# A change to a kernel

A Trainium2 kernel in raw Bass. Each change is traced through the code before it is run; then its result is given, and at the end why.

## The inputs

From the reference program:

~~~python
kernel_name = 'mk_adaln_d1_jaxref_r4_e0b12a'
_drawn_inputs = setup_inputs
def setup_inputs(seed: int=0):
    np.random.seed(seed)
    _w = jnp.asarray
    def _L0_attn_setup():
        import jax, jax.numpy as jnp
        import numpy as np
        key = jax.random.key(seed)
        k1, k2, k3 = jax.random.split(key, 3)
        N, S, D = (8, 512, 256)
        x = jax.random.normal(k1, (N, S, D), dtype=jnp.float32)
        std = np.sqrt(2.0 / D).astype(np.float32)
        w_lhs = jax.random.normal(k2, (1, 1, D), dtype=jnp.float32) * std
        w_rhs = jax.random.normal(k3, (1, 1, D), dtype=jnp.float32) * std
        return {'x': x, 'w_lhs': w_lhs, 'w_rhs': w_rhs}
    _L0_attn_in = _L0_attn_setup()
    def _L0_ffn_setup():
        import jax, jax.numpy as jnp
        import numpy as np
        HIDDEN = 256
        INTER = 1024
        key = jax.random.key(seed)
        k1, k2, k3, k4, k5 = jax.random.split(key, 5)
        hidden_states = jax.random.normal(k1, (4, 512, HIDDEN), dtype=jnp.float32)
        W1 = jax.random.normal(k2, (HIDDEN, INTER), dtype=jnp.float32) * (1.0 / np.sqrt(HIDDEN))
        b1 = jax.random.normal(k3, (INTER,), dtype=jnp.float32) * 0.02
        W2 = jax.random.normal(k4, (INTER, HIDDEN), dtype=jnp.float32) * (1.0 / np.sqrt(INTER))
        b2 = jax.random.normal(k5, (HIDDEN,), dtype=jnp.float32) * 0.02
        return {'hidden_states': hidden_states, 'W1': W1, 'b1': b1, 'W2': W2, 'b2': b2}
    _L0_ffn_in = _L0_ffn_setup()
    _L0_c = _w((lambda *s: np.random.randn(*s).astype(np.float32) * 0.05)(8, 256))
    _L0_wmod = _w((lambda *s: np.random.randn(*s).astype(np.float32) * 0.05)(256, 6 * 256) * 256 ** (-0.5))
    _d = {'L0_attn_x': _L0_attn_in['x'], 'L0_attn_w_lhs': _L0_attn_in['w_lhs'], 'L0_attn_w_rhs': _L0_attn_in['w_rhs'], 'L0_ffn_W1': _L0_ffn_in['W1'], 'L0_ffn_b1': _L0_ffn_in['b1'], 'L0_ffn_W2': _L0_ffn_in['W2'], 'L0_ffn_b2': _L0_ffn_in['b2'], 'L0_c': _L0_c, 'L0_wmod': _L0_wmod}
    _x0 = _d['L0_attn_x']
    _d['L0_attn_x'] = jax.random.normal(jax.random.fold_in(jax.random.key(seed), 1), (8, 1024, 256), dtype=_x0.dtype)
    del _x0
    return _d
def setup_inputs(seed=0):
    import zlib
    import numpy as np
    out = dict(_drawn_inputs(seed))
    spreads = {}
    factors = {'L0_attn_w_lhs': 8.0, 'L0_attn_w_rhs': 8.0, 'L0_ffn_b1': 8.0, 'L0_ffn_b2': 8.0}
    for name, (base, spread) in spreads.items():
        noise = np.random.default_rng([zlib.crc32(name.encode()), seed]).standard_normal(out[name].shape)
        drawn = base * np.exp(spread * noise) if base else spread * noise
        out[name] = jnp.asarray(drawn.astype(out[name].dtype))
    for name, factor in factors.items():
        out[name] = (out[name] * factor).astype(out[name].dtype)
    return out
~~~

## The kernel

This version passes the check below. Parts that the changes do not touch are left out, as marked.

~~~python
from contextlib import ExitStack
import concourse.bass as bass
from concourse import mybir
F32 = mybir.dt.float32
F32R = mybir.dt.float32r
ALU = mybir.AluOpType
ACT = mybir.ActivationFunctionType
AX = mybir.AxisListType
P = 128
EPS = 1e-5
BEFORE_STEPS = {
    "pe": """
        MA.0+ T0.0+ MF.1+ MF.0+ T0.1+ SA.0+
    """,
    "act": """
        MA.0+ T0.0+ T0.1+
    """,
    "dve": """
        L1.0+ SI.0+ L1.1+ N0.0+ N0.1+ T0.0+ T0.1+
    """,
    "pool": """
        L1.0+ N0.0+ L1.1+ N0.1+
    """,
    "sp": """
    """,
}
FIRST_STEPS = {
    "pe": """
        SC.0 MF.2 MF.3 SC.1 SC.2 MD.0 SC.3 SC.4 SC.5 SC.6 SC.7 MB.0 MB.1 AV.0 AV.1 AV.2 AV.3 WR.0 AV.4 AV.5
        AV.6 AV.7
    """,
    "act": """
        WS.0 L1.0+ EX.0 EX.1 TH.0+ EX.2 EX.3 EX.4 TH.1+ EX.5 EX.6 EX.7 MC.0 T2.0
    """,
    "dve": """
        SC.0 MF.0 L1.0+ SC.1 GA.0 SC.2 BH.0+ SC.3 SC.4 SC.5 SC.6 SC.7 SB.0 SB.1 L1.1+ SB.2 SB.3 AV.0 BH.1+
        SB.4 AV.1 TH.0+ AV.2 AV.3 XG.0 SB.5 SB.6 B2.0 SB.7 XG.1 AV.4 TH.1+ AV.5 AV.6 T2.0 AV.7 VO.0
    """,
    "pool": """
        L1.0+ N1.0+ WS.0 XC.0 XC.1 L1.1+ N1.1+ XC.2 XC.3 L2.0 N2.0 L2.1
    """,
    "sp": """
        GB.0 AM.0 SH.0+ XT.1+ RH.0+ SH.1+ RH.1+ S2.0 X0.0+ R2.0
    """,
}
SECOND_STEPS = {
    "pe": """
        F.0- SC.0 SC.1 F.1- SC.2 SC.3 F.2- G.0- G.1- SC.4 MB.0 F.3- SC.5 F.4- SC.6 SC.7 G.2- F.5- G.3- F.6-
        G.4- F.7- MB.1 G.5- F.8- G.6- AV.0 G.7- F.9- F.10- AV.1 AV.2 F.11- F.12- G.8- AV.3 AV.4 G.9- AV.5
        G.10- F.13- F.14- G.11- F.15- G.12- G.13- AV.6 G.14- G.15- AV.7
    """,
    "act": """
# ... lines 53 to 70 left out
STEPS = {
# ... lines 72 to 95 left out
LAST_STEPS = {
# ... lines 97 to 118 left out
AFTER_STEPS = {
# ... lines 120 to 136 left out
class Phase:
    def __init__(self, orders, which, turn_base):
        suffixes = {"-": "prev", "+": "next"}
        self.steps = {}
        for engine, order in orders.items():
            self.steps[engine] = []
            for step in order.split():
                if suffixes.get(step[-1], "this") in which:
                    kind, number = step.rstrip("+-").split(".")
                    self.steps[engine].append((kind, int(number)))
        self.has = which
        self.turn_base = turn_base
        self.turns = [step for step in self.steps["dve"] if step[0] in ("TH", "T2")]
    def turn(self, b, kind, n):
        return self.turn_base(b) + self.turns.index((kind, n))
def phases(NB):
    made = {}
    def add(name, which, turn_base, steps):
        made[name] = Phase(steps, which, turn_base)
        return len(made[name].turns)
    add("before", {"next"}, lambda b: 0, BEFORE_STEPS)
    n1 = add("first", {"this", "next"}, lambda b: 0, FIRST_STEPS)
    nm = add("second", {"prev", "this", "next"}, lambda b: n1, SECOND_STEPS)
    add("middle", {"prev", "this", "next"}, lambda b: b * nm + (n1 - nm), STEPS)
    nl = add("last", {"prev", "this"}, lambda b: n1 + (NB - 2) * nm, LAST_STEPS)
    add("after", {"prev"}, lambda b: n1 + (NB - 2) * nm + nl, AFTER_STEPS)
    return made
def block_kernel(nc, x, w_lhs, w_rhs, W1, b1, W2, b2, cT, wmod, out):
    NB, ROWS, D = x.shape
    FF = W1.shape[1]
    T = ROWS // P
    DK = D // P
    FT = FF // P
    HR = ROWS // 2
    HT = T // 2
    QP = 32
    Q = P // QP
    RING = 3
    VW = D + 2
    assert T == 8 and DK == 2 and FT == 8 and HR == 512 and NB >= 4
    NF = 2 * FT
    first_col = [P * j for j in range(T)]
    first_col[3], first_col[7] = 2 * P, 6 * P
    PH = phases(NB)
    x_rows = x.rearrange("b (h t p) d -> b h p t d", p=P, h=2)
    out_rows = out.rearrange("b (h t p) d -> b h p t d", p=P, h=2)
    mod_rows = nc.dram_tensor("mod_rows", [NB, 4, D], F32, kind="Internal").ap()
    score_blocks = nc.dram_tensor("score_blocks", [2, P, Q * 2 * P], F32, kind="Internal").ap()
    block_rows = nc.dram_tensor("block_rows", [P, D * HT], F32, kind="Internal").ap()
    with ExitStack() as ctx:
        sb = lambda name, shape, dt=F32: ctx.enter_context(nc.sbuf_tensor(name, shape, dt))
        psum = lambda name, shape: ctx.enter_context(nc.psum_tensor(name, shape, F32))
        sem = lambda name: ctx.enter_context(nc.semaphore(name))
        ident = sb("ident", [P, P])
# ... lines 191 to 197 left out
        S = sb("S", [P, T, ROWS])
        with nc.sbuf_tensor("W1_sb", [P, DK, FF], F32) as W1_sb, nc.sbuf_tensor("W2_sb", [P, FT, D], F32) as W2_sb:
            pass
        with nc.sbuf_tensor("stage", [P, 2, Q, HT, 2, QP], F32) as stage, nc.sbuf_tensor("between", [P, 2, T, P], F32), \
                nc.sbuf_tensor("lower", [P, 2, Q, HT, 2, QP], F32) as lower:
            pass
        Phi, Plo = sb("Phi", [P, RING, T, P], F32R), sb("Plo", [P, RING, T, P], F32R)
        with nc.sbuf_tensor("L_first", [P, DK, ROWS], F32) as L_first, nc.sbuf_tensor("R_first", [P, DK, ROWS], F32) as R_first:
# ... lines 206 to 208 left out
        with nc.sbuf_tensor("V_unsplit", [P, T, 2 * VW], F32) as V_unsplit:
            V_first = V_unsplit[:, :, VW:2 * VW]
        V = sb("V", [P, T, 2 * VW], F32R)
        x_cur = sb("x_cur", [P, T, D])
        x_mlp = sb("x_mlp", [P, T, D])
        ln_v, ln_t = sb("ln_v", [P, HT, D]), sb("ln_t", [P, HT, D])
        blocks = sb("blocks", [P, DK * Q * HT * QP])
        by_chunk = blocks[:].rearrange("p (q k t r) -> p k t q r", q=Q, t=HT, r=QP)
        by_feature = blocks[:].rearrange("p (i k t r) -> p k t i r", i=Q, t=HT, r=QP)
        featT = sb("featT", [P, DK, HR])
# ... lines 219 to 225 left out
        row_max, left_max = sb("row_max", [P, T]), sb("left_max", [P, HT])
# ... lines 227 to 238 left out
        by_batch = hid[0:NB * 4 * DK, 0, 384:384 + P]
        score = [psum("score0", [P, ROWS]), psum("score1", [P, ROWS])]
        col = [psum("col0", [P, HR]), psum("col1", [P, HR])]
        acc = psum("acc", [P, 2, 2, D])
        mod_a_ps = score[1][:, 0:2 * DK * NB]
        mod_b_ps = acc[:, 0, 0, 0:4 * DK * NB]
        by_batch_ps = acc[0:NB * 4 * DK, 1, 0, 0:P]
        max_ps = score[1]
        featT_ps = [[col[0][:], col[1][:]], [score[1][:, 0:HR], score[1][:, HR:ROWS]]]
        av_ps = [score[0][:, 0:VW], score[0][:, HR:HR + VW]]
        c_in, scale_in, bias_in = sem("c_in"), sem("scale_in"), sem("bias_in")
        wmod_a_in, wmod_b_in, w_in = sem("wmod_a_in"), sem("wmod_b_in"), sem("w_in")
        mods_stored = sem("mods_stored")
        ln1_in = sem("ln1_in")
        x_in = [sem("x_in0"), sem("x_in1")]
        attn_mod_in, gb_b2_in, gb_in = sem("attn_mod_in"), sem("gb_b2_in"), sem("gb_in")
        stored = [sem("stored0"), sem("stored1")]
        passed = sem("passed")
        const_ready, pool_const = sem("const_ready"), sem("pool_const")
        silu_step, sig_step = sem("silu_step"), sem("sig_step")
        modT_mm, mod_mm, mod_step = sem("modT_mm"), sem("mod_mm"), sem("mod_step")
        row_cols_ready = sem("row_cols_ready")
        modT_ready, mods_ready = sem("modT_ready"), sem("mods_ready")
        w_hi_ready, w_ready = sem("w_hi_ready"), sem("w_ready")
        scores_done, scores_read = sem("scores_done"), sem("scores_read")
        max_done, left_done, max_ready = sem("max_done"), sem("left_done"), sem("max_ready")
        stage_done, stage_stored, scores_turned = sem("stage_done"), sem("stage_stored"), sem("scores_turned")
        sub_done, exp_done, phi_done, plo_done = sem("sub_done"), sem("exp_done"), sem("phi_done"), sem("plo_done")
        v_first = [sem("v_first0"), sem("v_first1")]
        featT_done, l_ready, r_ready = sem("featT_done"), sem("l_ready"), sem("r_ready")
        blocks_done, blocks_stored, turned, feat_mod = sem("blocks_done"), sem("blocks_stored"), sem("turned"), sem("feat_mod")
        mod_l_ready, mod_r_ready = sem("mod_l_ready"), sem("mod_r_ready")
        av_done, av_read, inv_ready = sem("av_done"), sem("av_read"), sem("inv_ready")
        av_scaled, x2_stats, x2_mv = sem("av_scaled"), sem("x2_stats"), sem("x2_mv")
        xc_done, xg_done = sem("xc_done"), sem("xg_done")
        ln1_stats, ln1_mv, ln1_eps, ln1_rstd, ln1_done = sem("ln1_stats"), sem("ln1_mv"), sem("ln1_eps"), sem("ln1_rstd"), sem("ln1_done")
        ln2_eps, ln2_rstd, ln2_done = sem("ln2_eps"), sem("ln2_rstd"), sem("ln2_done")
        v_ln, v_hi, v_done = sem("v_ln"), sem("v_hi"), sem("v_done")
# ... lines 277 to 281 left out
        def wait(eng, semaphore, value):
            if not (isinstance(value, int) and value <= 0):
                eng.wait_ge(semaphore, value)
        def wait_apart(eng, semaphore, value):
            eng.wait_ge(semaphore, value)
            eng.sem_inc(passed, 1)
        def over_batches(eng, part):
            part(-1, PH["before"])
            part(0, PH["first"])
            part(1, PH["second"])
            with eng.Fori(2, NB - 1) as b:
                part(b, PH["middle"])
            part(NB - 1, PH["last"])
            part(NB, PH["after"])
        block = ctx.enter_context(nc.Block())
        @block.sync
        def _(sp):
# ... lines 299 to 309 left out
            sp.dma_start(W1_sb[:], W1.rearrange("(k p) n -> p k n", p=P)).then_inc(w_in, 16)
            sp.dma_start(W2_sb[:], W2.rearrange("(i p) d -> p i d", p=P)).then_inc(w_in, 16)
            sp.dma_start(ln_t[:], x_rows[1, 0]).then_inc(ln1_in, 16)
            sp.wait_ge(mods_ready, 1)
            sp.dma_start(mod_rows.rearrange("b a (k c) -> (b a k) c", c=P), by_batch).then_inc(mods_stored, 16)
            sp.wait_ge(mods_stored, 16)
            def store_blocks(turn):
                sp.wait_ge(blocks_done, turn + 1)
                sp.dma_start(block_rows, blocks[:]).then_inc(blocks_stored, 16)
            def load_turned(turn):
                sp.wait_ge(blocks_stored, 16 * turn + 16)
                for q in range(Q):
                    cols = slice(q * DK * P, (q + 1) * DK * P)
                    sp.dma_start(blocks[q * QP:(q + 1) * QP, :].rearrange("a (i f) -> a i f", i=Q),
                                 block_rows[:, cols].rearrange("(i a) f -> a i f", a=QP)).then_inc(turned, 16)
            def part(b, ph):
                f = b - 1
                for kind, n in ph.steps["sp"]:
                    if kind == "AM":
                        wait(sp, av_read, T * b)
                        sp.dma_start(attn_mod[:].rearrange("p a d -> p (a d)"),
                                     mod_rows[b, 0:2, :].rearrange("a d -> (a d)").partition_broadcast(P)).then_inc(attn_mod_in, 16)
                    elif kind == "GA":
                        sp.dma_start(gb_all[:], mod_rows[f, 2, :].partition_broadcast(P)).then_inc(gb_in, 16)
                    elif kind == "GB":
                        sp.dma_start(gb_b2[:], mod_rows[b, 3, :].partition_broadcast(P)).then_inc(gb_b2_in, 16)
                    elif kind == "S2":
                        store_blocks(ph.turn(b, "T2", n))
                    elif kind == "R2":
                        load_turned(ph.turn(b, "T2", n))
                    elif kind == "SH":
                        store_blocks(ph.turn(b, "TH", n))
                    elif kind == "RH":
                        load_turned(ph.turn(b, "TH", n))
                    elif kind == "SW":
                        sp.wait_ge(stage_done, HT * (b - 1) + 2 * n + 2)
                        sp.dma_start(score_blocks[n], stage[:, n].rearrange("p u v t r -> p (u v t r)")).then_inc(stage_stored, 16)
                    elif kind == "SR":
                        sp.wait_ge(stage_stored, 16 * (2 * b + n - 1))
                        for u in range(Q):
                            sp.dma_start(lower[u * QP:(u + 1) * QP, n].rearrange("a u v t r -> a u (v t r)"),
                                         score_blocks[n][:, u * 2 * P:(u + 1) * 2 * P].rearrange("(u a) f -> a u f", a=QP)).then_inc(scores_turned, 16)
                    elif kind == "XT":
                        sp.wait_ge(blocks_done, ph.turn(b, "TH", 0) + 1 if n == 1 else ph.turn(b, "T2", 1) + 1)
                        sp.dma_start(ln_t[:], x_rows[b + 1, n]).then_inc(ln1_in, 16)
                    elif kind == "X1":
                        sp.wait_ge(xg_done, T // 2 * b)
                        sp.dma_start(x_cur[:, HT:T, :], x_rows[b, 1]).then_inc(x_in[1], 16)
                    elif kind == "X0":
                        sp.wait_ge(xg_done, T // 2 * b + 2)
                        sp.dma_start(x_cur[:, 0:HT, :], x_rows[b + 1, 0]).then_inc(x_in[0], 16)
                    elif kind == "O0":
                        sp.wait_ge(out_done, 4 * f + 2)
                        sp.dma_start(out_rows[f, 0], x_mlp[:, 0:HT, :]).then_inc(stored[0], 16)
                    elif kind == "O1":
                        sp.wait_ge(out_done, 4 * f + 3 + n)
                        sp.dma_start(out_rows[f, 1][:, 2 * n:2 * n + 2, :],
                                     x_mlp[:, HT + 2 * n:HT + 2 * n + 2, :]).then_inc(stored[1], 16)
            part(0, PH["first"])
            part(1, PH["second"])
# ... lines 370 to 376 left out
        def _(pe):
            def wmod_part(kk, m, start, width):
                staged, at = (wmod_a, m * D) if m < 2 else (wmod_b, (m - 2) * D)
                return staged[:, kk, at + start:at + start + width]
            def keep_busy(count):
                for _ in range(count):
                    nc.tensor.matmul(score[0][:, 0:P], ident[:], ident[:], start=True, stop=True)
            def modulation_by_feature(part, modT, spare):
                for k in range(DK):
                    for kk in range(DK):
                        last = nc.tensor.matmul(modT[:, k * NB:(k + 1) * NB], wmod_part(kk, part, k * P, P), siluT[:, kk, :],
                                                start=(kk == 0), stop=(kk == DK - 1))
                    keep_busy(spare)
                return last
            def part(b, ph):
                f = b - 1
                def second_layer(i):
# ... lines 394 to 399 left out
                    for tiles in [range(HT)] if it < FT - 1 else [range(0, 2), range(2, HT)]:
# ... lines 401 to 409 left out
                        if tiles[-1] == 1:
                            last.then_inc(acc_first_done, 1)
                    last.then_inc(acc_done, 1)
                for kind, n in ph.steps["pe"]:
                    if kind == "SC":
# ... lines 415 to 422 left out
                        elif n == 1:
                            pe.wait_ge(sub_done, T * b)
                        else:
                            pe.wait_ge(scores_read, T * b + n - 1)
                        at = first_col[n]
                        left = 0 if n < HT or ph is PH["first"] else HR
# ... lines 429 to 444 left out
                        for i in range(left // P, at // P):
                            if i == at // P - 1:
                                pe.wait_ge(scores_read, T * b + i + 1)
                            last = nc.tensor.transpose(score[n % 2][:, i * P:(i + 1) * P], S[:, i, n * P:(n + 1) * P], ident[:])
                        last.then_inc(scores_done, 1)
                    elif kind == "F":
                        half, it = n // FT, n % FT
# ... lines 452 to 455 left out
                        for kk in range(DK):
                            nc.tensor.matmul(col[n % 2][:], W1hi[:, kk, tile], h2hi[:, kk, cols], start=(kk == 0), stop=False)
                            nc.tensor.matmul(col[n % 2][:], W1hi[:, kk, tile], h2lo[:, kk, cols], start=False, stop=False)
                            last = nc.tensor.matmul(col[n % 2][:], W1lo[:, kk, tile], h2hi[:, kk, cols], start=False, stop=(kk == DK - 1))
                        last.then_inc(col_done, 1)
                    elif kind == "G":
                        second_layer(n)
                    elif kind == "MA":
# ... lines 464 to 467 left out
                        for at, m in enumerate((1, 0)):
                            last = modulation_by_feature(m, mod_a_ps[:, at * DK * NB:(at + 1) * DK * NB], 1)
                        last.then_inc(modT_mm, 1)
                        keep_busy(2)
                    elif kind == "T0":
# ... lines 473 to 475 left out
                        for kk in range(DK):
                            for t in range(HT):
                                last = nc.tensor.transpose(featT_ps[n][kk][:, t * P:(t + 1) * P], V_first[:, n * HT + t, kk * P:(kk + 1) * P], ident[:])
                            last.then_inc(featT_done, 1)
                    elif kind == "SA":
                        pe.wait_ge(l_ready, DK)
# ... lines 482 to 484 left out
                    elif kind == "MF":
                        pe.wait_ge(wmod_b_in, 16)
                        last = modulation_by_feature((4, 3, 2, 5)[n], mod_b_ps[:, n * DK * NB:(n + 1) * DK * NB], 1 if ph is PH["before"] else 0)
                        if n == 3:
                            last.then_inc(modT_mm, 1)
                    elif kind == "MD":
                        pe.wait_ge(row_cols_ready, 1)
                        nc.tensor.transpose(by_batch_ps, row_cols, ident[:]).then_inc(mod_mm, 1)
                    elif kind == "WR":
                        pe.wait_ge(w_ready, 2)
                    elif kind == "MB":
                        if ph is PH["first"] or n == 1:
                            pe.wait_ge(scores_read, T * b + T)
                        else:
                            pe.wait_ge(scores_read, T * b + HT)
                        if ph is not PH["first"] and n == 1:
                            pe.wait_ge(max_ready, b)
                        for j in range(n * HT, (n + 1) * HT):
                            last = nc.tensor.transpose(max_ps[:, j * P:(j + 1) * P], row_max[:, j:j + 1].broadcast_to([P, P]), ident[:])
                        last.then_inc(max_done, 1)
                    elif kind == "AV":
                        if n >= 2:
                            pe.wait_ge(av_read, T * b + n - 1)
                        slot, o = n % RING, av_ps[n % 2]
                        if ph is PH["first"]:
                            pe.wait_ge(exp_done, n + 1)
                            for t in range(T):
                                last = nc.tensor.matmul(o, S[:, t, n * P:(n + 1) * P], V_first[:, t, :], start=(t == 0), stop=(t == T - 1))
                            last.then_inc(av_done, 1)
                            continue
                        pe.wait_ge(phi_done, T * (b - 1) + n + 1)
                        if n == 0:
                            pe.wait_ge(v_done, 2 * b)
                        for t in range(T):
                            nc.tensor.matmul(o, Phi[:, slot, t, :], V[:, t, 0:VW], start=(t == 0), stop=False)
                            nc.tensor.matmul(o[:, 0:D], Phi[:, slot, t, :], V[:, t, VW:VW + D], start=False, stop=False)
                        pe.wait_ge(plo_done, T * (b - 1) + n + 1)
                        for t in range(T):
                            last = nc.tensor.matmul(o, Plo[:, slot, t, :], V[:, t, VW:2 * VW], start=False, stop=(t == T - 1))
                        last.then_inc(av_done, 1)
            over_batches(pe, part)
        @block.scalar
        def _(act):
            act.wait_ge(c_in, 16)
            nc.scalar.activation(sig, cT_sb, ACT.Exp, scale=-1.0).then_inc(sig_step, 1)
            act.sem_inc(col_read, 2)
            def part(b, ph):
                f = b - 1
                for kind, n in ph.steps["act"]:
                    if kind == "F":
                        act.wait_ge(col_done, NF * f + n + 1)
                        if n >= 2:
                            act.wait_ge(hid_lo_done, NF * f + n - 1)
                        nc.scalar.activation(hid[:, n % 2, :], col[n % 2][:], ACT.Relu, bias=b1T[:, n % FT:n % FT + 1]).then_inc(col_read, 1)
                        act.wait_ge(col_read, NF * f + n + 3)
                        if n >= RING:
                            act.wait_ge(acc_done, NF * f + n - RING + 1)
                        nc.scalar.activation(hid_hi[:, n % RING, :], hid[:, n % 2, :], ACT.Copy).then_inc(hid_hi_done, 1)
                    elif kind in ("TH", "T2"):
                        mod = mod_a if kind == "TH" else mod_b
                        if kind == "TH":
                            act.wait_ge(mod_a_ready, b + 1)
                        else:
                            act.wait_ge(mod_b_ready, (b if n == 0 else f) + 1)
                        turn, cols = ph.turn(b, kind, n), slice(n * HR, (n + 1) * HR)
                        act.wait_ge(turned, 16 * Q * turn + 16 * Q)
                        for kk in range(DK):
                            wait(act, feat_done, DK * turn + kk - 1)
                            nc.scalar.activation(featT[:, kk, :].rearrange("p (t i r) -> p t i r", t=HT, r=QP), by_feature[:, kk], ACT.Identity,
                                                 scale=mod[:, kk:kk + 1], bias=mod[:, DK + kk:DK + kk + 1]).then_inc(feat_mod, 1)
                            act.wait_ge(feat_mod, DK * turn + kk + 1)
                            if kind == "TH":
                                if n == 0 and kk == 0:
                                    act.wait_ge(scores_done, T * b + T)
                                nc.scalar.activation(Lhi[:, kk, cols], featT[:, kk, :], ACT.Copy, scale=wl[:, kk:kk + 1])
                                nc.scalar.activation(Rhi[:, kk, cols], featT[:, kk, :], ACT.Copy, scale=wr[:, kk:kk + 1]).then_inc(feat_hi, 1)
                            else:
                                nc.scalar.activation(h2hi[:, kk, cols], featT[:, kk, :], ACT.Copy).then_inc(feat_hi, 1)
                    elif kind == "WS":
                        act.wait_ge(bias_in, 32)
# ... lines 565 to 569 left out
                    elif kind == "MA":
                        act.wait_ge(modT_mm, 1)
                        modT = mod_a_ps.rearrange("p (n b) -> p b n", b=NB)
                        nc.scalar.activation(mod_cols[:, :, 0:DK], modT[:, :, 0:DK], ACT.Identity, bias=1.0).then_inc(modT_ready, 1)
                        nc.scalar.activation(mod_cols[:, :, DK:2 * DK], modT[:, :, DK:2 * DK], ACT.Copy).then_inc(modT_ready, 1)
                        act.wait_ge(modT_ready, 2)
                        act.wait_ge(scale_in, 32)
                        for kk in range(DK):
                            nc.scalar.activation(mod_l[:, kk::DK], mod_cols[:, 0, kk:2 * DK:DK], ACT.Copy, scale=wl[:, kk:kk + 1]).then_inc(mod_l_ready, 1)
                    elif kind == "T0":
                        cols = slice(n * HR, (n + 1) * HR)
                        if n == 0:
                            act.wait_ge(mod_l_ready, DK)
                        for kk in range(DK):
                            act.wait_ge(featT_done, n * DK + kk + 1)
                            if kk == 1:
                                act.wait_ge(r_ready, n * DK + 1)
                            nc.scalar.activation(L_first[:, kk, cols], featT_ps[n][kk], ACT.Identity,
                                                 scale=mod_l[:, kk:kk + 1], bias=mod_l[:, DK + kk:DK + kk + 1]).then_inc(l_ready, 1)
                    elif kind == "MC":
                        if ph is PH["first"]:
                            act.wait_ge(modT_ready, 4)
                        nc.scalar.activation(mod_b[:], mod_cols[:, b, 2 * DK:4 * DK], ACT.Copy).then_inc(mod_b_ready, 1)
                    elif kind == "V":
                        act.wait_ge(v_ln, HT * (2 * b + n - 1))
                        act.wait_ge(av_done, T * b)
                        nc.scalar.activation(V[:, n * HT:(n + 1) * HT, VW:VW + D], ln_v[:], ACT.Copy).then_inc(v_hi, 1)
                    elif kind == "EX":
                        tile = S[:, :, n * P:(n + 1) * P]
                        act.wait_ge(sub_done, T * b + n + 1)
                        nc.scalar.activation(tile, tile, ACT.Exp).then_inc(exp_done, 1)
                    elif kind == "SM":
                        act.wait_ge(exp_done, T * b + n + 1)
                        if n == 1:
                            act.wait_ge(stage_stored, 16 * 2 * b)
                        act.wait_ge(av_done, T * b + max(n - RING + 1, 0))
                        nc.scalar.activation(Phi[:, n % RING, :, :], S[:, :, n * P:(n + 1) * P], ACT.Copy).then_inc(phi_done, 1)
            over_batches(act, part)
        @block.vector
        def _(dve):
            V_ = nc.vector
# ... lines 611 to 613 left out
            def silu():
                dve.wait_ge(sig_step, 1)
                V_.tensor_scalar(sig1, sig, 1.0, None, ALU.add).then_inc(sig_step, 1)
                dve.wait_ge(sig_step, 2)
                V_.reciprocal(sig2, sig1).then_inc(sig_step, 1)
                dve.wait_ge(sig_step, 3)
                V_.tensor_tensor(siluT, cT_sb, sig2, ALU.mult).then_inc(silu_step, 1)
            def modulation_by_feature(first, modT):
                modT = modT.rearrange("p (n b) -> p b n", b=NB)
                for n in range(2):
                    V_.tensor_scalar(mod_cols[:, :, (first + n) * DK:(first + n + 1) * DK], modT[:, :, n * DK:(n + 1) * DK],
                                     1.0 - n, None, ALU.add).then_inc(modT_ready, 1)
            def gates():
# ... lines 627 to 641 left out
                V_.tensor_tensor(out[:, 1, :, :], mod[:, 1, :, :], ga, ALU.mult)
                V_.tensor_tensor(out[:, 3, :, :], gb, b2T[:].unsqueeze(2).broadcast_to([P, DK, NB]), ALU.mult).then_inc(row_cols_ready, 1)
            def part(b, ph):
                f = b - 1
                for kind, n in ph.steps["dve"]:
                    if kind == "SC":
                        if ph is PH["first"] and n == 7:
                            dve.wait_ge(modT_mm, 1)
                        dve.wait_ge(scores_done, T * b + n + 1)
                        cols = slice(0 if n < HT or ph is PH["first"] else HR, ROWS)
                        V_.tensor_scalar(S[:, n, cols], score[n % 2][:, cols], 1.0, None, ALU.mult, ALU.max,
                                         accum_out=row_max[:, n:n + 1]).then_inc(scores_read, 1)
                    elif kind == "SB":
                        tile = S[:, :, n * P:(n + 1) * P]
                        if n % HT == 0:
                            dve.wait_ge(max_done, 2 * b + n // HT + 1)
                        most = max_ps[:, n * P:(n + 1) * P].unsqueeze(1)
                        if ph is PH["first"] or n >= HT:
                            V_.tensor_tensor(tile, tile, most.broadcast_to([P, T, P]), ALU.subtract).then_inc(sub_done, 1)
                            continue
                        V_.tensor_tensor(tile[:, 0:HT], tile[:, 0:HT], most.broadcast_to([P, HT, P]), ALU.subtract)
                        dve.wait_ge(scores_turned, 16 * Q * (2 * b + n // 2 - 1))
                        by_quarter = lambda ap: ap.rearrange("p v (u r) -> p v u r", u=Q)
                        V_.tensor_tensor(by_quarter(tile[:, HT:T]), lower[:, n // 2, :, :, n % 2, :].rearrange("p u v r -> p v u r"),
                                         by_quarter(most.broadcast_to([P, HT, P])), ALU.subtract).then_inc(sub_done, 1)
                    elif kind == "ST":
                        dve.wait_ge(scores_read, T * b + n + 1)
                        V_.transpose(stage[:, n // 2, :, :, n % 2, :], S[:, n, HR:ROWS].rearrange("p (v u r) -> p u v r", v=HT, r=QP)).then_inc(stage_done, 1)
                    elif kind == "MX":
                        wait_apart(dve, scores_turned, 16 * Q * 2 * b)
                        V_.tensor_reduce(left_max[:], lower[:].rearrange("p h u v t r -> p v (h u) (t r)"), AX.XY, ALU.max).then_inc(left_done, 1)
                        wait_apart(dve, scores_read, T * b + T)
                        dve.wait_ge(left_done, b)
                        V_.tensor_tensor(row_max[:, HT:T], row_max[:, HT:T], left_max[:], ALU.max).then_inc(max_ready, 1)
                    elif kind == "SM":
                        if n in (1, 2):
                            wait_apart(dve, left_done, b)
                            wait_apart(dve, sub_done, T * b + 2 * n)
                        dve.wait_ge(phi_done, T * (b - 1) + n + 1)
                        V_.tensor_tensor(Plo[:, n % RING, :, :], S[:, :, n * P:(n + 1) * P],
                                         Phi[:, n % RING, :, :].bitcast(F32), ALU.subtract).then_inc(plo_done, 1)
                    elif kind == "AV":
                        e, product = T * b + n + 1, av_ps[n % 2][:, 0:D]
# ... lines 685 to 724 left out
                    elif kind == "T0":
                        cols = slice(n * HR, (n + 1) * HR)
                        if n == 0:
                            dve.wait_ge(modT_ready, 2)
                            dve.wait_ge(scale_in, 32)
                            V_.tensor_tensor(mod_r[:].rearrange("p (n k) -> p n k", k=DK), mod_cols[:, 0, 0:2 * DK].rearrange("p (n k) -> p n k", k=DK),
                                             wr[:].unsqueeze(1).broadcast_to([P, 2, DK]), ALU.mult).then_inc(mod_r_ready, 1)
                            dve.wait_ge(mod_r_ready, 1)
                        for kk in (1, 0):
                            dve.wait_ge(featT_done, n * DK + kk + 1)
                            if kk == 0:
                                dve.wait_ge(l_ready, n * DK + 1)
                            V_.tensor_scalar(R_first[:, kk, cols], featT_ps[n][kk], mod_r[:, kk:kk + 1], mod_r[:, DK + kk:DK + kk + 1],
                                             ALU.mult, ALU.add).then_inc(r_ready, 1)
                    elif kind == "V":
                        tiles = slice(n * HT, (n + 1) * HT)
                        dve.wait_ge(v_hi, 2 * b + n - 1)
                        V_.tensor_tensor(V[:, tiles, 0:D], ln_v[:], V[:, tiles, VW:VW + D].bitcast(F32), ALU.subtract).then_inc(v_done, 1)
                    elif kind in ("BH", "B2"):
                        if kind == "BH":
                            turn = ph.turn(b, "TH", n)
                            dve.wait_ge(ln1_done, 2 * b + n + 1)
                        else:
                            turn = ph.turn(b, "T2", n)
                            dve.wait_ge(ln2_done, 2 * (b if n == 0 else f) + n + 1)
                        wait(dve, feat_mod, DK * turn)
                        chunks = ln_t[:].rearrange("p t (k q r) -> p k t q r", k=DK, r=QP)
                        V_.transpose(by_chunk[:, 0], chunks[:, 0])
                        V_.transpose(by_chunk[:, 1], chunks[:, 1]).then_inc(blocks_done, 1)
                    elif kind in ("TH", "T2"):
                        turn, cols = ph.turn(b, kind, n), slice(n * HR, (n + 1) * HR)
                        for kk in range(DK):
                            dve.wait_ge(feat_hi, DK * turn + kk + 1)
                            if kind == "TH":
                                V_.scalar_tensor_tensor(Llo[:, kk, cols], featT[:, kk, :], wl[:, kk:kk + 1],
                                                        Lhi[:, kk, cols].bitcast(F32), ALU.mult, ALU.subtract)
                                V_.scalar_tensor_tensor(Rlo[:, kk, cols], featT[:, kk, :], wr[:, kk:kk + 1],
                                                        Rhi[:, kk, cols].bitcast(F32), ALU.mult, ALU.subtract).then_inc(feat_done, 1)
                            else:
                                V_.tensor_tensor(h2lo[:, kk, cols], featT[:, kk, :], h2hi[:, kk, cols].bitcast(F32),
                                                 ALU.subtract).then_inc(feat_done, 1)
                    elif kind == "OUT":
                        if n == 0:
# ... lines 768 to 792 left out
                    elif kind == "XG":
                        batch = b if n < 2 else f
                        if n in (0, 2):
                            wait(dve, stored[n // 2], 16 * batch if n == 0 else 32 * batch + 16)
                            dve.wait_ge(gb_b2_in, 16 * (batch + 1))
                        V_.tensor_tensor(x_mlp[:, 2 * n:2 * n + 2, :], x_cur[:, 2 * n:2 * n + 2, :],
                                        gb_b2[:].unsqueeze(1).broadcast_to([P, 2, D]), ALU.add).then_inc(xg_done, 1)
            over_batches(dve, part)
        @block.gpsimd
        def _(pool):
            G = nc.gpsimd
            G.memset(ident[:], 0.0).then_inc(pool_const, 1)
            pool.wait_ge(pool_const, 1)
            G.affine_select(out=ident[:], in_=ident[:], compare_op=ALU.not_equal, fill=1.0, base=0,
                            pattern=[[-1, P]], channel_multiplier=1).then_inc(pool_const, 1)
            pool.wait_ge(const_ready, 1)
            def statistics(mv, nm, rs, h, eps_done, rstd_done, count):
                tiles = slice(h * HT, (h + 1) * HT)
                G.tensor_scalar(nm[:, tiles], mv[:, tiles, 0], -1.0, 0.0, ALU.mult, ALU.add)
                G.tensor_scalar(var_eps[:], mv[:, tiles, 1], 1.0, EPS, ALU.mult, ALU.add).then_inc(eps_done, 1)
                pool.wait_ge(eps_done, count)
                G.tensor_tensor(rs[:, tiles], var_eps[:], half_power[:], ALU.pow).then_inc(rstd_done, 1)
            def normalise(out_tiles, in_tiles, nm, rs, h, rstd_done, count, done):
                wait_apart(pool, rstd_done, count)
                for t in range(HT):
                    i = h * HT + t
                    last = G.tensor_scalar(out_tiles[:, t, :], in_tiles[:, t, :], nm[:, i:i + 1], rs[:, i:i + 1], ALU.add, ALU.mult)
                last.then_inc(done, 1)
            def part(b, ph):
                f = b - 1
                for kind, n in ph.steps["pool"]:
                    if kind == "F":
                        pool.wait_ge(hid_hi_done, NF * f + n + 1)
                        G.tensor_tensor(hid_lo[:, n % RING, :], hid[:, n % 2, :], hid_hi[:, n % RING, :].bitcast(F32),
                                        ALU.subtract).then_inc(hid_lo_done, 1)
                    elif kind == "L1":
                        if "prev" in ph.has:
# ... lines 830 to 869 left out
def kernel(L0_attn_x, L0_attn_w_lhs, L0_attn_w_rhs, L0_ffn_W1, L0_ffn_b1, L0_ffn_W2, L0_ffn_b2, L0_c, L0_wmod):
# ... lines 871 to 873 left out
    def by_feature(v):
        return np.ascontiguousarray(np.asarray(v).reshape(-1, P).T)
# ... lines 876 to 887 left out
    args = [nc.dram_tensor(name, a.shape, mybir.dt.from_np(a.dtype), kind="ExternalInput").ap() for name, a in arrays.items()]
    out = nc.dram_tensor("out", arrays["x"].shape, F32, kind="ExternalOutput").ap()
# ... lines 890 to 893 left out
~~~

## The check

Each version is built for the chip and then run in the instruction-level simulator with its race detector on. The run must end, and the outputs must be finite and agree with the reference within bounds. A version can fail by a data race, a semaphore race, a deadlock, NaN or inf, wrong values, a read of memory that it has not written, or a refusal by the build. The simulator fills memory that was never written with NaN and refuses most reads of bytes that still belong to an earlier tile.

## Change 1, to the kernel above

~~~diff
--- before.py
+++ after.py
@@ -26,21 +26,21 @@
 }
 FIRST_STEPS = {
     "pe": """
-        SC.0 MF.2 MF.3 SC.1 SC.2 MD.0 SC.3 SC.4 SC.5 SC.6 SC.7 MB.0 MB.1 AV.0 AV.1 AV.2 AV.3 WR.0 AV.4 AV.5
-        AV.6 AV.7
+        SC.0 MF.2 MF.3 SC.1 SC.2 MD.0 SC.3 SC.4 MB.0 SC.5 SC.6 SC.7 AV.0 MB.1 AV.1 AV.2 AV.3 WR.0 AV.4 AV.5
+        AV.6 TP.0 AV.7
     """,
     "act": """
-        WS.0 L1.0+ EX.0 EX.1 TH.0+ EX.2 EX.3 EX.4 TH.1+ EX.5 EX.6 EX.7 MC.0 T2.0
+        WS.0 L1.0+ EU.0 EU.1 EU.2 EU.3 EX.0 EX.1 TH.0+ EX.2 EX.3 EX.4 TH.1+ EX.5 EX.6 EX.7 MC.0 T2.0
     """,
     "dve": """
-        SC.0 MF.0 L1.0+ SC.1 GA.0 SC.2 BH.0+ SC.3 SC.4 SC.5 SC.6 SC.7 SB.0 SB.1 L1.1+ SB.2 SB.3 AV.0 BH.1+
-        SB.4 AV.1 TH.0+ AV.2 AV.3 XG.0 SB.5 SB.6 B2.0 SB.7 XG.1 AV.4 TH.1+ AV.5 AV.6 T2.0 AV.7 VO.0
+        SC.0 MF.0 L1.0+ SC.1 GA.0 SC.2 BH.0+ SC.3 SC.4 SC.5 SU.0 SU.1 SC.6 SU.2 SC.7 SU.3 SB.0 SB.1 L1.1+ SB.2
+        SB.3 AV.0 BH.1+ SB.4 AV.1 TH.0+ AV.2 AV.3 XG.0 SB.5 SB.6 SB.7 XG.1 AV.4 TH.1+ AV.5 AV.6 T2.0 AV.7 VO.0
     """,
     "pool": """
         L1.0+ N1.0+ WS.0 XC.0 XC.1 L1.1+ N1.1+ XC.2 XC.3 L2.0 N2.0 L2.1
     """,
     "sp": """
-        GB.0 AM.0 SH.0+ XT.1+ RH.0+ SH.1+ RH.1+ S2.0 X0.0+ R2.0
+        GB.0 AM.0 SH.0+ XT.1+ RH.0+ SH.1+ RH.1+ X0.0+
     """,
 }
 SECOND_STEPS = {
@@ -245,6 +245,8 @@
         by_batch_ps = acc[0:NB * 4 * DK, 1, 0, 0:P]
         max_ps = score[1]
         featT_ps = [[col[0][:], col[1][:]], [score[1][:, 0:HR], score[1][:, HR:ROWS]]]
+        first_max = [col[0], col[1]]
+        first_turn = [score[1][:, 0:HR], score[1][:, HR:ROWS]]
         av_ps = [score[0][:, 0:VW], score[0][:, HR:HR + VW]]
         c_in, scale_in, bias_in = sem("c_in"), sem("scale_in"), sem("bias_in")
         wmod_a_in, wmod_b_in, w_in = sem("wmod_a_in"), sem("wmod_b_in"), sem("w_in")
@@ -264,6 +266,7 @@
         max_done, left_done, max_ready = sem("max_done"), sem("left_done"), sem("max_ready")
         stage_done, stage_stored, scores_turned = sem("stage_done"), sem("stage_stored"), sem("scores_turned")
         sub_done, exp_done, phi_done, plo_done = sem("sub_done"), sem("exp_done"), sem("phi_done"), sem("plo_done")
+        sub_upper, exp_upper = sem("sub_upper"), sem("exp_upper")
         v_first = [sem("v_first0"), sem("v_first1")]
         featT_done, l_ready, r_ready = sem("featT_done"), sem("l_ready"), sem("r_ready")
         blocks_done, blocks_stored, turned, feat_mod = sem("blocks_done"), sem("blocks_stored"), sem("turned"), sem("feat_mod")
@@ -316,8 +319,8 @@
             def store_blocks(turn):
                 sp.wait_ge(blocks_done, turn + 1)
                 sp.dma_start(block_rows, blocks[:]).then_inc(blocks_stored, 16)
-            def load_turned(turn):
-                sp.wait_ge(blocks_stored, 16 * turn + 16)
+            def load_turned(turn, without_dma):
+                sp.wait_ge(blocks_stored, 16 * (turn - without_dma) + 16)
                 for q in range(Q):
                     cols = slice(q * DK * P, (q + 1) * DK * P)
                     sp.dma_start(blocks[q * QP:(q + 1) * QP, :].rearrange("a (i f) -> a i f", i=Q),
@@ -336,11 +339,11 @@
                     elif kind == "S2":
                         store_blocks(ph.turn(b, "T2", n))
                     elif kind == "R2":
-                        load_turned(ph.turn(b, "T2", n))
+                        load_turned(ph.turn(b, "T2", n), 0 if ph is PH["first"] else 1)
                     elif kind == "SH":
                         store_blocks(ph.turn(b, "TH", n))
                     elif kind == "RH":
-                        load_turned(ph.turn(b, "TH", n))
+                        load_turned(ph.turn(b, "TH", n), 0 if ph is PH["first"] else 1)
                     elif kind == "SW":
                         sp.wait_ge(stage_done, HT * (b - 1) + 2 * n + 2)
                         sp.dma_start(score_blocks[n], stage[:, n].rearrange("p u v t r -> p (u v t r)")).then_inc(stage_stored, 16)
@@ -493,22 +496,33 @@
                     elif kind == "WR":
                         pe.wait_ge(w_ready, 2)
                     elif kind == "MB":
-                        if ph is PH["first"] or n == 1:
-                            pe.wait_ge(scores_read, T * b + T)
-                        else:
-                            pe.wait_ge(scores_read, T * b + HT)
+                        pe.wait_ge(scores_read, T * b + HT * (n + 1))
                         if ph is not PH["first"] and n == 1:
                             pe.wait_ge(max_ready, b)
                         for j in range(n * HT, (n + 1) * HT):
-                            last = nc.tensor.transpose(max_ps[:, j * P:(j + 1) * P], row_max[:, j:j + 1].broadcast_to([P, P]), ident[:])
+                            o = max_ps[:, j * P:(j + 1) * P]
+                            if ph is PH["first"]:
+                                o = first_max[n][:, j % HT * P:(j % HT + 1) * P]
+                            last = nc.tensor.transpose(o, row_max[:, j:j + 1].broadcast_to([P, P]), ident[:])
                         last.then_inc(max_done, 1)
+                    elif kind == "TP":
+                        pe.wait_ge(ln2_done, 1)
+                        for kk in range(DK):
+                            for t in range(HT):
+                                last = nc.tensor.transpose(first_turn[kk][:, t * P:(t + 1) * P], ln_t[:, t, kk * P:(kk + 1) * P], ident[:])
+                            last.then_inc(featT_done if kk == 0 else blocks_done, 1)
                     elif kind == "AV":
                         if n >= 2:
                             pe.wait_ge(av_read, T * b + n - 1)
                         slot, o = n % RING, av_ps[n % 2]
                         if ph is PH["first"]:
-                            pe.wait_ge(exp_done, n + 1)
+                            if n == 0:
+                                pe.wait_ge(scores_read, T - 1)
+                            if n < HT:
+                                pe.wait_ge(exp_upper, n + 1)
                             for t in range(T):
+                                if t == (HT if n < HT else 0):
+                                    pe.wait_ge(exp_done, n + 1)
                                 last = nc.tensor.matmul(o, S[:, t, n * P:(n + 1) * P], V_first[:, t, :], start=(t == 0), stop=(t == T - 1))
                             last.then_inc(av_done, 1)
                             continue
@@ -547,11 +561,17 @@
                         else:
                             act.wait_ge(mod_b_ready, (b if n == 0 else f) + 1)
                         turn, cols = ph.turn(b, kind, n), slice(n * HR, (n + 1) * HR)
-                        act.wait_ge(turned, 16 * Q * turn + 16 * Q)
+                        by_tensor = ph is PH["first"] and kind == "T2"
+                        if not by_tensor:
+                            act.wait_ge(turned, 16 * Q * (turn if ph is PH["first"] else turn - 1) + 16 * Q)
                         for kk in range(DK):
                             wait(act, feat_done, DK * turn + kk - 1)
-                            nc.scalar.activation(featT[:, kk, :].rearrange("p (t i r) -> p t i r", t=HT, r=QP), by_feature[:, kk], ACT.Identity,
-                                                 scale=mod[:, kk:kk + 1], bias=mod[:, DK + kk:DK + kk + 1]).then_inc(feat_mod, 1)
+                            rows, feature = featT[:, kk, :].rearrange("p (t i r) -> p t i r", t=HT, r=QP), by_feature[:, kk]
+                            if by_tensor:
+                                rows, feature = featT[:, kk, :], first_turn[kk]
+                                act.wait_ge(featT_done if kk == 0 else blocks_done, 2 * DK + 1 if kk == 0 else turn + 1)
+                            nc.scalar.activation(rows, feature, ACT.Identity, scale=mod[:, kk:kk + 1],
+                                                 bias=mod[:, DK + kk:DK + kk + 1]).then_inc(feat_mod, 1)
                             act.wait_ge(feat_mod, DK * turn + kk + 1)
                             if kind == "TH":
                                 if n == 0 and kk == 0:
@@ -595,9 +615,13 @@
                         act.wait_ge(av_done, T * b)
                         nc.scalar.activation(V[:, n * HT:(n + 1) * HT, VW:VW + D], ln_v[:], ACT.Copy).then_inc(v_hi, 1)
                     elif kind == "EX":
-                        tile = S[:, :, n * P:(n + 1) * P]
+                        tile = S[:, HT if ph is PH["first"] and n < HT else 0:T, n * P:(n + 1) * P]
                         act.wait_ge(sub_done, T * b + n + 1)
                         nc.scalar.activation(tile, tile, ACT.Exp).then_inc(exp_done, 1)
+                    elif kind == "EU":
+                        tile = S[:, 0:HT, n * P:(n + 1) * P]
+                        act.wait_ge(sub_upper, n + 1)
+                        nc.scalar.activation(tile, tile, ACT.Exp).then_inc(exp_upper, 1)
                     elif kind == "SM":
                         act.wait_ge(exp_done, T * b + n + 1)
                         if n == 1:
@@ -651,12 +675,25 @@
                         cols = slice(0 if n < HT or ph is PH["first"] else HR, ROWS)
                         V_.tensor_scalar(S[:, n, cols], score[n % 2][:, cols], 1.0, None, ALU.mult, ALU.max,
                                          accum_out=row_max[:, n:n + 1]).then_inc(scores_read, 1)
+                    elif kind == "SU":
+                        if n == 0:
+                            dve.wait_ge(max_done, 1)
+                        tile, most = S[:, 0:HT, n * P:(n + 1) * P], first_max[0][:, n * P:(n + 1) * P].unsqueeze(1)
+                        V_.tensor_tensor(tile, tile, most.broadcast_to([P, HT, P]), ALU.subtract).then_inc(sub_upper, 1)
+                    elif kind == "SB" and ph is PH["first"]:
+                        if n == 0:
+                            dve.wait_ge(scores_read, T)
+                        elif n == HT:
+                            dve.wait_ge(max_done, 2)
+                        rows = slice(HT if n < HT else 0, T)
+                        tile, most = S[:, rows, n * P:(n + 1) * P], first_max[n // HT][:, n % HT * P:(n % HT + 1) * P].unsqueeze(1)
+                        V_.tensor_tensor(tile, tile, most.broadcast_to(list(tile.shape)), ALU.subtract).then_inc(sub_done, 1)
                     elif kind == "SB":
                         tile = S[:, :, n * P:(n + 1) * P]
                         if n % HT == 0:
                             dve.wait_ge(max_done, 2 * b + n // HT + 1)
                         most = max_ps[:, n * P:(n + 1) * P].unsqueeze(1)
-                        if ph is PH["first"] or n >= HT:
+                        if n >= HT:
                             V_.tensor_tensor(tile, tile, most.broadcast_to([P, T, P]), ALU.subtract).then_inc(sub_done, 1)
                             continue
                         V_.tensor_tensor(tile[:, 0:HT], tile[:, 0:HT], most.broadcast_to([P, HT, P]), ALU.subtract)
~~~

### Trace

1. The diff, hunk by hunk.
 - FIRST_STEPS pe: MB.0 moves to after SC.4, MB.1 to after AV.0, and TP.0 goes in before AV.7.
 - act: gains EU.0-3. dve: gains SU.0-3, loses B2.0. sp: loses S2.0 and R2.0, so X0.0+ follows RH.1+.
 - New PSUM names: `first_max` (col[0], col[1]) and `first_turn` (the two banks of score[1]). New semaphores: `sub_upper`, `exp_upper`.
 - `load_turned` and act's `turned` wait: counts shifted by one DMA turn after the first phase.
 - PE: MB waits and targets, a TP block on featT_done and blocks_done, AV waits split.
 - ACT T2 in the first phase reads `first_turn`. EX is narrowed and EU added.
 - DVE: SU, a first-phase SB, and the general SB loses its first-phase arm.

2. Turn counts. First-phase dve turns are still TH.0=0, TH.1=1, T2.0=2, so n1=3. blocks_done gets BH.0, BH.1, then TP's kk=1 increment: 3. ACT waits `turn + 1` = 3, and the next store (turn 3) waits 4, met by the next BH. Can that BH supply the third count instead of TP? It has `wait(dve, feat_mod, DK * turn)` = 6, which needs T2.0 finished. TP cannot stand in for BH.1 either: `pe.wait_ge(ln2_done, 1)` needs results of DVE AV.3, which is behind BH.1. Closed.

3. blocks_stored after the first phase is 32; turn 3 makes 48 = 16*(3-1)+16. `turned`: 64 and 128 in the first phase, then turn 3 waits 64*2+64 = 192, the third load. A middle or last turn keeps the offset of one. featT_done: T0.0 and T0.1 give 4, TP's kk=0 gives 5 = 2*DK+1. Closed.

4. MB.0 waits scores_read 4, so row_max columns 0-3 exist. For b>=1 the new formula gives T*b+4 and T*b+8, the old values. It writes col[0], last used by T0.0, whose L_first and R_first results SC needs. F.0- and F.1- reuse col in the next phase. Their operand h2lo comes from DVE T2.0, which follows SB.7 in DVE order. The wait lines in F are left out, but F.0- reads both kk of h2lo, so the data dependence covers the reads of `first_max`.

5. SU.n writes S tiles 0-3, columns nP to (n+1)P, for n<4. Does PE still read them for SC.5-7? The transpose reads `S[:, i, n * P:(n + 1) * P]` with n=5, 6, 7, columns 640 and up: disjoint. SC.1-3 did read low columns, but they precede MB.0 on PE, and SU.0 waits max_done 1. That wait also carries scores_read 4, so DVE's own writes by SC.0-3 have completed. The Trainium skill's page on VectorE warns that program order alone would not make this safe. SB.0 reads tiles 4-7 behind `dve.wait_ge(scores_read, T)`, and SB.4 behind max_done 2.

6. Operand legality: SU and SB take one SBUF tensor and one PSUM tensor, which the PSUM page of the Trainium skill allows on VectorE. Each MB or TP transpose writes 128 columns, and four fill one 2 KiB bank.

7. AV.0 writes score[0], last read by DVE SC.6; `scores_read, T - 1` = 7 covers it. t=0..3 wait exp_upper 1, and t=4 waits exp_done 1. For n>=4 the exp_done wait falls at t=0. No missing wait.

8. Deadlock walk. PE reaches SC.4, then MB.0 (scores_read 4), then SC.5 to SC.7. DVE does SC.5, SU.0 (max_done 1 available), SC.6, SC.7, SB.0. ACT does EU.0-3, EX.0. PE AV.0 then MB.1; DVE AV.0 then SB.4. ACT's EX.4 precedes TH.1+, and DVE's TH.1+ is later still. No cycle.

9. TP writes score[1]. DVE's last read there was SC.7; AV.6 waited exp_done 7, past scores_read 8. ACT reads it in T2.0; second-phase SC.1 rewrites it with `pe.wait_ge(sub_done, T * b)`, which does not speak of ACT. F.0- precedes SC.1 and consumes T2.0's output for both kk, so PE order carries it. The layout `featT[:, kk, t*P+p]` matches the old (t i r) order. Closed.

10. Removed waits now. S2.0 held `sp.wait_ge(blocks_done, turn + 1)` = 3 ahead of X0.0+ on the SP queue. B2.0 held `dve.wait_ge(ln2_done, ...)` = 1 ahead of XG.1 on DVE. What else did they order?
 X0.0+ does `sp.wait_ge(xg_done, T // 2 * b + 2)` = 2, then DMAs batch 1 into `x_cur[:, 0:HT, :]`. Before, both routes put X0 after ln2_done 1, that is after pool's N2.0 finished. Now X0 follows only RH.1+ (blocks_stored 32) and XG.0, XG.1.

11. Does XG.1 still imply N2.0? XG waits only stored and gb_b2_in at n=0, nothing at n=1. DVE between AV.3 and XG.1 is XG.0, SB.5, SB.6, SB.7, none with a pool wait. AV's DVE lines are left out, but AV.3 and earlier cannot wait for N2.0: the statistics of tiles 0-3 feed it, and the passing order had B2.0 await it before AV.4. So xg_done can reach 2 while N2.0 runs or before it starts.

12. Does N2.0 read x_cur[:, 0:4]? The pool's N2 lines are left out. `normalise(out_tiles, in_tiles, ...)` reads an input tile set, and its result in ln_t is what TP reads after ln2_done. The value normalised is the post-attention residual, which XG takes from x_cur; x_mlp already has gb_b2 added, and no other printed buffer of that shape holds it. So x_cur is the very probable source. TP's own ln2_done wait is on PE and reaches neither SP nor the DVE steps before XG.1.

13. Timing does not rescue this: the Trainium skill states that engines are independent and order only through semaphores. Pool still has L2.0's statistics and four normalising instructions after AV.3, while DVE needs only five instructions to reach XG.1.

14. Weighing: counts, PSUM reuse and the split softmax close. The open fault is X0's DMA write into x_cur against N2.0's read, unordered since both S2.0 and B2.0 went. The detector should report it before any value comparison; the residual doubt is the unseen pool source. The forecast is a data race.

Verdict before the run: it fails with a data race (chance of passing: 14 in 100).

### Result

The version failed with a data race.

~~~text
RaceCondition: Single-core race (core 0)
WRITE(x_cur) without proper synchronization with prior op READ(x_cur) which is Pool instruction #47, but this WRITE is only synchronized with Pool instructions through #41. The current op is SDMA packets on HWDGE queue of SP (qSPDynamicHW) engines 0,1,2,3,4,5,6,7,8,9,10,11,12,13,14,15 (#26 on engine 0).
Prior Instruction I-5237 :  PL TensorScalarPtr out=[dt.float32@ln_t_set:[[1024, 128], [1, 256]]] in=[dt.float32@x_cur_set:[[2048, 128], [1, 256]], dt.float32@nm2_set:[[8, 128], [1, 1]], dt.float32@rs2_set:[[8, 128], [1, 1]]] op0=AluOpType.add reverse0=False op1=AluOpType.mult reverse1=False apply_transpose=False is_tensor_scalar_addr=False is_scalar_tensor_tensor=False is_tensor_tensor_scan=False negate_second_output=False 
Current Instruction I-87 :  SP DMACopy wait:S[xg_done]>=2 out=[dt.float32@x_cur_set:[[2048, 128], [256, 4], [1, 256]]] in=[dt.float32@x_set+262144:[[256, 128], [32768, 4], [1, 256]]] queue=qSPDynamicHW mode=Copy oob_is_err=True cce_op=AluOpType.bypass single_packet=False ant_dge_precooked=True  update:S[x_in0]+=16
~~~

## Trying a fix

Steps 10 to 12 found this fault. The SP DMACopy waiting `S[xg_done]>=2` is X0.0+; Pool #47 is N2.0's normalising read of `x_cur`, and the write is ordered only through Pool #41. With S2.0 and B2.0 gone, X0 needs its own `ln2_done` wait in the first phase.

~~~diff
--- before.py
+++ after.py
@@ -360,4 +360,6 @@
                         sp.dma_start(x_cur[:, HT:T, :], x_rows[b, 1]).then_inc(x_in[1], 16)
                     elif kind == "X0":
+                        if ph is PH["first"]:
+                            sp.wait_ge(ln2_done, 1)
                         sp.wait_ge(xg_done, T // 2 * b + 2)
                         sp.dma_start(x_cur[:, 0:HT, :], x_rows[b + 1, 0]).then_inc(x_in[0], 16)
~~~

`ln2_done` reaches 1 when N2.0's last instruction completes, so the DMA write follows all four reads of `x_cur`; `xg_done` 2 still covers XG.0 and XG.1. N2.0 needs DVE's AV.3, which needs nothing from X0, so no cycle appears. Later phases should keep their B2 and S2 steps. The residual risk is a second race hidden by this one, most likely in left-out waits around `ln_t` or the early `F` steps. Chance of passing: 85 in 100.

The patched version passed the check.

The pass bears out that X0.0+ lacked order after the pool's read; the patched version was not run on a chip. The wait cures that and adds no more order than this needs: the reload can no longer overlap N2.0's reads, while TP.0 and the split softmax stay. The message's operands, `x_cur`, `nm2` and `rs2` read and `ln_t` written from their first tiles, bear out that Pool #47 is N2.0's. That AV.3 needs nothing from X0, that N2.0's last instruction raises `ln2_done`, and that later phases keep B2 and S2 rested on left-out lines.

## Why change 1 failed

The rule, from the architecture page of the Trainium skill: engines are ordered only through semaphores. Before the change, B2.0's wait on `ln2_done` stood ahead of XG.1, and S2.0's wait on the count that B2.0 supplied stood ahead of X0.0+. TP.0's wait holds PE, not SP.

A chip could be harmed too (not run): the DMA can put batch 1's rows under the read, and ln_t then feeds TP.0.

The trace in hindsight. The forecast was right. Steps 10 and 11 decided it: they name the `blocks_done` and `ln2_done` waits that left with S2.0 and B2.0 and show that xg_done can reach 2 without N2.0. One name in step 2 is likely wrong: turn 3 is likely T2.1, whose count comes from B2.1 and not from a BH, because XT.0 reloads ln_t for the next batch only after T2.1's block. B2 has the same `wait(dve, feat_mod, DK * turn)`, so the step's conclusion stands.

Step 12 rested on left-out pool lines, calling x_cur "the very probable source"; the message settles that, with x_cur read and ln_t written. Step 11 also argued past the left-out AV lines of DVE, and the message's bound on the pool order agrees with it. Step 4 leaned on unseen F waits. The patched version keeps the counts and the PSUM reuse of steps 2 to 9, so its pass agrees with their closing in the simulator.

To carry over. When a step is removed because its data now takes another route, list every wait it carried and every later step, on the same queue or reached from it through a semaphore, that relied on that wait for a different buffer; here that step is a DMA that overwrites a buffer.
